# A change to a kernel

A Trainium2 kernel in raw Bass. Each change is traced through the code before it is run; then its result is given, and at the end why.

## The kernel

This version passes the check below. Parts that the changes do not touch are left out, as marked.

~~~python
from contextlib import ExitStack
from functools import partial
import concourse.bass as bass
from concourse import mybir
P = 128
CH = 4
SRC = CH
NB = 8
REL = 16
PARTS = 3
LN_EPS = 1e-5
SKIP = 1 << 20
SLOTS = 4
TYPE_TILES = 8
LINE_BLOCKS = 4
GATHER_SLOTS = 4
OUT_LAG = 5
UNIT = 4
LEAD = 5
PAIR = 2
LATE = 8
COEF_SLOTS = 3
MASK_TILES = 14
ALU = mybir.AluOpType
ACT = mybir.ActivationFunctionType
F32 = mybir.dt.float32
BF16 = mybir.dt.bfloat16
I32 = mybir.dt.int32
U32 = mybir.dt.uint32
U8 = mybir.dt.uint8
AX_X = mybir.AxisListType.X
def need(eng, sem, count):
    if isinstance(count, int) and count <= 0:
        return
    eng.wait_ge(sem, count)
class Chain:
    def __init__(self, eng, sem):
        self.eng, self.sem, self.count = eng, sem, 0
    def mark(self, ins):
        ins.then_inc(self.sem, 1)
        self.count += 1
        return self.count
    def need(self, at):
        self.eng.wait_ge(self.sem, at)
    def link(self, ins):
        self.need(self.mark(ins))
def gnn_kernel(nc, x, src_cols, dst_cols, dst_next_cols, dst_rows, dst_prev_rows, type_line,
               weight_cols, pool_w, pool_b, ln_pool_g, ln_pool_b, final_w, final_b, ln_final_g, ln_final_b,
               coeff_raw, weight, comp, bias, out):
    N, D = x.shape
    TILES = src_cols.shape[1]
    EP = TILES * P
    ROWS = CH * P
    DENSE = -(-N // ROWS)
    TAIL = (N - (DENSE - 1) * ROWS) // CH
    EDGE = -(-TILES // CH)
    GROUPS = DENSE + EDGE
    LAST_TILES = TILES - (EDGE - 1) * CH
    PAIRS = TILES // PAIR
    BLOCKS = -(-TILES // TYPE_TILES)
    LINES = -(-BLOCKS // LINE_BLOCKS)
    LINE_STEP = EDGE // 6
    TYPE_STEP = GROUPS - 13
    EDGE_ORDER = DENSE + 6
    DEGREES = TYPE_STEP - 2
    assert TILES % MASK_TILES == 0
    assert DENSE == TILES and D == P and (N - (DENSE - 1) * ROWS) % CH == 0 and TILES % PAIR == 0
    LAST_A = GROUPS + 6
    UNITS = -(-TILES // UNIT)
    LAST_C = UNITS + 2
    x1_table = nc.dram_tensor("x1_table", [N, D], F32).ap()
    mask_line = nc.dram_tensor("mask_line", [1, TILES * P], U8).ap()
    x_dst_table = nc.dram_tensor("x_dst_table", [P, TILES * D], F32).ap()
    coef_line = nc.dram_tensor("coef_line", [TILES, NB, P], F32).ap()
    with ExitStack() as ctx:
        def sb(name, shape, dt=F32):
            return ctx.enter_context(nc.sbuf_tensor(name, shape, dt))
        def sem(name):
            return ctx.enter_context(nc.semaphore(name))
        ident = sb("ident", [P, P])
        part_id = sb("part_id", [P, 1])
        row_mean = sb("row_mean", [P, 16])
        w_cen = sb("w_cen", [P, 12, D])
        vec_raw = sb("vec_raw", [P, 7, D])
        vec_cen = sb("vec_cen", [P, 3, D])
        bias3 = sb("bias3", [PARTS, CH * D], BF16)
        pool_bias3 = sb("pool_bias3", [PARTS, D], BF16)
        edge_beta3 = sb("edge_beta3", [PARTS, D], BF16)
        ones3 = sb("ones3", [PARTS, P], BF16)
        comp_blocks = sb("comp_blocks", [P, TYPE_TILES * NB])
        rel_row = sb("rel_row", [P, REL])
        types_i = sb("types_i", [TILES, P], I32)
        types_f = sb("types_f", [TILES, P])
        part_mask = sb("part_mask", [P, 2, PARTS])
        one = sb("one", [P, 1])
        ones_sq = sb("ones_sq", [P, P])
        soft = sb("soft", [P, 7])
        src_i = sb("src_i", [P, TILES], I32)
        dst_i = sb("dst_i", [P, TILES], I32)
        dst_n = sb("dst_n", [P, TILES], I32)
        scat_i = sb("scat_i", [P, TILES], I32)
        same_next = sb("same_next", [P, TILES])
        e_scale = sb("e_scale", [P, TILES])
        e_weight = sb("e_weight", [P, TILES])
        inv_deg = sb("inv_deg", [P, TILES])
        same_prev = sb("same_prev", [P, EP], U8)
        coefs = sb("coefs", [P, COEF_SLOTS, PAIR, NB, P])
        d_cur = sb("d_cur", [TILES, P], I32)
        d_prev = sb("d_prev", [TILES, P], I32)
        carry = sb("carry", [1, 3, P])
        carry_col = sb("carry_col", [TILES, 1])
        same_rows = sb("same_rows", [TILES, P], U8)
        rows = sb("rows", [P, SLOTS, CH + 1, D])
        x_dst = sb("x_dst", [P, SLOTS, D])
        xT = sb("xT", [P, 2, CH + 1, D])
        pooled = sb("pooled", [P, 2, D])
        work = sb("work", [P, 8 * CH, D])
        agg_now = sb("agg_now", [P, 2, CH, D])
        outb = sb("outb", [P, 2, CH, D])
        junk = sb("junk", [P, 2 * CH + 1, D], BF16)
        bn = sb("bn", [P, CH, 6])
        st = sb("st", [P, 8, 3 * CH + 1])
        power = sb("power", [P, 2, 2, 3 * CH + 1])
        agg_all = sb("agg_all", [P, EDGE * CH, D])
        y_root = sb("y_root", [P, EDGE * CH * D])
        w_raw = y_root[:, 0:12 * D].rearrange("p (w d) -> p w d", w=12)
        zero = pooled[:, 0, :]
        x1 = work[:, 0:2 * CH, :].rearrange("p (b c) d -> p b c d", b=2)
        x1T = work[:, 2 * CH:4 * CH, :].rearrange("p (b c) d -> p b c d", b=2)
        hn = work[:, 4 * CH:8 * CH, :].rearrange("p (b c) d -> p b c d", b=4)
        agg_line = agg_all[:, :, :].rearrange("p t d -> p (t d)")
        onehot = y_root[:, (EDGE - 4) * CH * D:(EDGE - 4) * CH * D + TILES * REL]
        onehot_t = x_dst[:, :, :].rearrange("p s d -> p (s d)")
        line_rows = outb[0:TYPE_TILES * NB, :, :, :].rearrange("p b c d -> p b (c d)")
        def bias_rows(k, n):
            return y_root[0:PARTS, (12 + 2 * k) * D:(12 + 2 * k + n) * D].rearrange("p (v d) -> p v d", v=n)
        def bias_halves(k, n):
            return y_root[0:PARTS, (20 + k) * D:(20 + k) * D + n * D // 2].bitcast(BF16).rearrange("p (v d) -> p v d", v=n)
        gathered = rows[:, :, :, :].rearrange("p s c d -> p (s c) d")
        out_tiles = work[:, 2 * UNIT:2 * UNIT + SLOTS * UNIT, :]
        seg = agg_now[0:TILES, :, :, :].rearrange("p b c d -> p (b c) d")
        prod = agg_all[:, 0:2 * NB * UNIT, :].rearrange("p (b m t) d -> p b m t d", b=2, m=NB)
        sums = agg_now[:, :, 0:UNIT, :]
        y_rows = work[:, 0:2 * UNIT, :].rearrange("p (b t) d -> p b t d", b=2)
        ps = ctx.enter_context(nc.psum_tensor("ps", [P, 8, 512], F32))
        def banks(a, n):
            return ps[:, a:a + n, :].rearrange("p b n -> p (b n)")
        XT, H = banks(0, 2), [banks(2, 1), banks(3, 1)]
        VT, HE, PT = banks(4, 1), ps[:, 5, 0:D], ps[:, 5, D:2 * D]
        Y = [banks(6, 1), banks(7, 1)]
        HALF = NB // 2
        DT = banks(1, 1)
        GT, GX, MT, ST = banks(4, 1), [banks(k, 1) for k in (4, 5, 0, 1)], [banks(2, 1), banks(3, 1)], [banks(6, 1), banks(7, 1)]
        TY = banks(5, 1)
        names = ("first_in", "pool_in", "rest_in", "coeff_in", "e_weight_in", "vectors_in", "bases_in", "rows_of_dst_in", "index_in", "edges_in", "mask_made", "mask_stored",
                 "types_in", "comp_in", "types_cast", "types_t", "onehot_made", "onehot_pe", "onehot_copied", "line_pe", "line_made", "const_ready", "ident_ready", "scat_ready",
                 "setup_dve", "bases_dve", "soft_dve", "soft_act", "pe_a", "act_a", "pe_b", "pe_e", "act_h", "dve_q", "act_q", "dve_m",
                 "dve_t", "dve_te", "pool_b", "beta_ready", "act_e", "scaled", "e_ready", "dve_v", "dve_x", "act_x", "dve_o", "pe_c", "pe_cp", "act_c", "dve_scan", "pe_d",
                 "act_y", "act_o", "dve_own", "deg_dve", "deg_pe", "root_centred", "col_sums", "root_ready", "c_own", "pe_g", "act_g",
                 "dve_prod", "pe_m", "dve_y", "dve_sum", "pe_s", "dve_r", "act_r", "act_out")
        S = {n: sem(n) for n in names}
        def sems(name, n):
            return [sem(f"{name}{j}") for j in range(n)]
        rows_in, dst_in, src_in = sems("rows_in", SLOTS), sems("dst_in", SLOTS), sems("src_in", SLOTS)
        dst_stored = sems("dst_stored", SLOTS)
        x1_stored, x1_scattered, out_stored = sems("x1_stored", 2), sems("x1_scattered", LEAD), sems("out_stored", 2)
        x1_in, out_scattered = sems("x1_in", GATHER_SLOTS), sems("out_scattered", SLOTS)
        line_stored, coefs_in = sems("line_stored", LINES), sems("coefs_in", COEF_SLOTS)
        masks_in = sems("masks_in", TILES // MASK_TILES)
        full = (DENSE - 1) * ROWS
        x_groups, x1_groups, out_groups = (
            t[0:full, :].rearrange("(g p c) d -> g p (c d)", p=P, c=CH) for t in (x, x1_table, out))
        x_tail, x1_tail, out_tail = (t[full:N, :].rearrange("(p c) d -> p (c d)", c=CH) for t in (x, x1_table, out))
        W_TOP, W_POOL, W_BOT, W_ROOT, W_BASE = 0, 1, 2, 3, 4
        GAM_F, BET_F, GAM_P, BET_P = 3, 4, 5, 6
        N_CONST = 9
        X1_ACT = CH - 1
        def tiles_in(q):
            return min(UNIT, TILES - q * UNIT)
        def products_upto(q, h, j):
            pairs = tiles_in(q) // PAIR
            return q * (UNIT // PAIR) * 2 + h * pairs + j + 1
        def line_of(c, k):
            r, rest = divmod(c - TYPE_STEP - 2 - k, LINE_STEP)
            return r if rest == 0 and 0 <= r < LINES else None
        def blocks_of(r):
            return range(r * LINE_BLOCKS, min((r + 1) * LINE_BLOCKS, BLOCKS))
        def tiles_of(block):
            return min(TYPE_TILES, TILES - block * TYPE_TILES)
        RES, TOP, ROOT, EDG = 0, CH, 2 * CH, 3 * CH
        def cols(a, b):
            return slice(a * D, b * D)
        def is_group(c, k):
            return 0 <= c - k < GROUPS
        def is_dense(c, k):
            return 0 <= c - k < DENSE
        def is_tile(c, k):
            return 0 <= c - LATE - k < TILES
        def since(c, first, every):
            assert (c - first) % every == 0
            return (c - first) // every
        def x1_tile(g, m):
            return x1[:, g % 2, m, :] if g < DENSE else agg_all[:, (g - DENSE) * CH + m, :]
        block = ctx.enter_context(nc.Block(no_gpsimd_drain=True))
        @block.sync
        def _(sp):
            def load(c):
                g, slot = c, c % SLOTS
                flat = rows[:, slot, 0:CH, :].rearrange("p c d -> p (c d)")
                if c == DENSE - 1:
                    into, of = flat[0:TAIL], x_tail
                elif c < DENSE:
                    into, of = flat, x_groups[g]
                elif c == GROUPS - 1:
                    into, of = flat[:, 0:LAST_TILES * D], x_dst_table[:, (g - DENSE) * CH * D:TILES * D]
                else:
                    into, of = flat, x_dst_table[:, bass.ds((g - DENSE) * CH * D, CH * D)]
                sp.dma_start(into, of).then_inc(rows_in[slot], 16)
            sp.dma_start(w_raw[:, W_TOP, :], final_w[0:D, :]).then_inc(S["first_in"], 16)
            load(0)
            load(1)
            for w, ap in ((W_BOT, final_w[D:2 * D, :]), (W_ROOT, weight[NB])):
                sp.dma_start(w_raw[:, w, :], ap).then_inc(S["rest_in"], 16)
            load(2)
            for tile, ap in ((d_cur, dst_rows), (d_prev, dst_prev_rows)):
                sp.dma_start(tile[:, :], ap).then_inc(S["rows_of_dst_in"], 16)
            load(3)
            sp.dma_start(w_raw[:, W_POOL, :], pool_w).then_inc(S["pool_in"], 16)
            def coef_load(q):
                r = q * PAIR // (TYPE_TILES * LINE_BLOCKS)
                sp.wait_ge(line_stored[r], 16 * len(blocks_of(r)))
                used = q - COEF_SLOTS
                if used >= 0:
                    sp.wait_ge(S["dve_prod"], products_upto(used * PAIR // UNIT, 1, used % (UNIT // PAIR)))
                sp.dma_start(coefs[:, q % COEF_SLOTS, :, :, :].rearrange("p t b e -> p (t b e)"),
                             coef_line[q * PAIR:(q + 1) * PAIR].rearrange("(o t) b e -> o (t b e)", o=1)
                             .broadcast_to([P, PAIR * NB * P])).then_inc(coefs_in[q % COEF_SLOTS], 16)
            def step(s):
                c = s
                b = c % 2
                if c == 2:
                    sp.wait_ge(S["mask_made"], 1)
                    sp.dma_start(mask_line.rearrange("o (t e) -> (o t) e", e=P), same_rows[:, :]).then_inc(S["mask_stored"], 16)
                if c == 4:
                    sp.wait_ge(S["mask_stored"], 16)
                k = c - 4
                if 0 <= k < 2 * len(masks_in) and k % 2 == 0:
                    part = slice(k // 2 * MASK_TILES * P, (k // 2 + 1) * MASK_TILES * P)
                    sp.dma_start(same_prev[:, part], mask_line[:, part].broadcast_to([P, MASK_TILES * P])) \
                        .then_inc(masks_in[k // 2], 16)
                if is_tile(c, 0):
                    t = c - LATE
                    slot = t % SLOTS
                    sp.wait_ge(dst_in[slot], 16 * (t // SLOTS + 1))
                    sp.dma_start(x_dst_table[:, bass.ds(t * D, D)], x_dst[:, slot, :]).then_inc(dst_stored[slot], 16)
                if DENSE <= c + 1 < GROUPS:
                    tiles = min((c + 2 - DENSE) * CH, TILES)
                    for j in range(SLOTS):
                        sp.wait_ge(dst_stored[j], 16 * len(range(j, tiles, SLOTS)))
                if is_group(c, -1) and c + 1 >= SLOTS:
                    sp.wait_ge(S["dve_v"], s - 2)
                    load(c + 1)
                if c == 24:
                    sp.dma_start(w_cen[:, W_BASE:W_BASE + NB, :], weight[0:NB].rearrange("b k n -> k b n")) \
                        .then_inc(S["bases_in"], 16)
                if c == 26:
                    sp.dma_start(types_i[:, :], type_line.rearrange("o (t e) -> (o t) e", e=P)) \
                        .then_inc(S["types_in"], 16)
                    sp.wait_ge(S["const_ready"], N_CONST)
                if 28 <= c < 28 + TYPE_TILES:
                    k = c - 28
                    sp.dma_start(comp_blocks[k * REL:(k + 1) * REL, k * NB:(k + 1) * NB], comp) \
                        .then_inc(S["comp_in"], 16)
                if is_dense(c, 4):
                    sp.wait_ge(S["act_x"], s - 3)
                    sp.wait_ge(S["dve_x"], s - 3)
                    b_ = x1[:, b, :, :].rearrange("p c d -> p (c d)")
                    tail = c - 4 == DENSE - 1
                    sp.dma_start(x1_tail if tail else x1_groups[s - 4], b_[0:TAIL] if tail else b_) \
                        .then_inc(x1_stored[b], 16)
                if is_dense(c, 7):
                    sp.wait_ge(S["dve_o"], s - 6)
                    b_ = outb[:, b, :, :].rearrange("p c d -> p (c d)")
                    tail = c - 7 == DENSE - 1
                    sp.dma_start(out_tail if tail else out_groups[s - 7], b_[0:TAIL] if tail else b_) \
                        .then_inc(out_stored[b], 16)
                r = line_of(c, 3)
                if r is not None:
                    sp.wait_ge(S["line_made"], r + 1)
                    for j, k in enumerate(blocks_of(r)):
                        n = tiles_of(k)
                        sp.dma_start(coef_line[k * TYPE_TILES:k * TYPE_TILES + n].rearrange("t b e -> (t b) e"),
                                     line_rows[0:n * NB, r % 2, j * P:(j + 1) * P]).then_inc(line_stored[r], 16)
                if 0 <= c - TYPE_STEP - 10 < COEF_SLOTS:
                    coef_load(c - TYPE_STEP - 10)
            for s in range(LAST_A + 1):
                step(s)
            for q in range(COEF_SLOTS, PAIRS):
                coef_load(q)
        @block.gpsimd
        def _(pool):
            for tile, ap in ((src_i, src_cols), (dst_i, dst_cols)):
                pool.dma_start(tile[:, :], ap).then_inc(S["index_in"], 16)
            pool.memset(zero[:, :], 0.0).then_inc(S["const_ready"], 1)
            pool.memset(one[:, :], 1.0).then_inc(S["const_ready"], 1)
            pool.memset(ones3[:, :], 1.0).then_inc(S["const_ready"], 1)
            pool.memset(ones_sq[:, :], 1.0).then_inc(S["const_ready"], 1)
            pool.iota(part_id[:, :], [[0, 1]], base=0, channel_multiplier=1,
                      allow_small_or_imprecise_dtypes=True).then_inc(S["const_ready"], 1)
            pool.memset(agg_all[:, TILES:EDGE * CH, :], 0.0).then_inc(S["const_ready"], 1)
            pool.memset(carry[:, :, :], 0.0).then_inc(S["const_ready"], 1)
            pool.memset(comp_blocks[:, :], 0.0).then_inc(S["const_ready"], 1)
            pool.iota(rel_row[:, :], [[1, REL]], base=0, channel_multiplier=0,
                      allow_small_or_imprecise_dtypes=True).then_inc(S["const_ready"], 1)
            pool.wait_ge(S["const_ready"], N_CONST)
            pool.affine_select(out=ident[:, :], in_=zero[:, :], compare_op=ALU.not_equal, fill=1.0, base=0,
                               pattern=[[-1, P]], channel_multiplier=1).then_inc(S["ident_ready"], 1)
            pool.wait_ge(S["index_in"], 16 * 2)
            last_node = pool.to_reg(N - 1)
            def indirect(*args):
                return pool.indirect_dma_start(*args, bounds_check=last_node, oob_is_err=False)
            def by(columns, t):
                return bass.IndirectOffsetOnAxis(ap=columns[:, t:t + 1].bitcast(U32), axis=0)
            def gather(rows_of, table, columns, t):
                return pool.indirect_dma_start(rows_of, None, table, by(columns, t))
            def gather_src(t):
                slot = t % SLOTS
                gather(rows[:, slot, SRC, :], x[:, :], src_i, t).then_inc(src_in[slot], 16)
            def gather_dst(t):
                slot = t % SLOTS
                indirect(x_dst[:, slot, :], None, x[:, :], by(dst_i, t)).then_inc(dst_in[slot], 16)
            def scale_src(t):
                slot = t % SLOTS
                pool.wait_ge(src_in[slot], 16 * (t // SLOTS + 1))
                r = rows[:, slot, SRC, :]
                pool.tensor_tensor(r, r, e_scale[:, t:t + 1].broadcast_to([P, D]), ALU.mult).then_inc(S["scaled"], 1)
            def step(s):
                b = s % 2
                if s == 3:
                    pool.wait_ge(S["vectors_in"], 16 * 4)
                if is_dense(s, 3):
                    pool.wait_ge(S["dve_t"], s - 2)
                    h = hn[:, (s - 3) % SLOTS, :, :]
                    pool.tensor_tensor(h, h, vec_raw[:, BET_F:BET_F + 1, :].broadcast_to([P, CH, D]),
                                       ALU.add).then_inc(S["pool_b"], 1)
                if is_tile(s, -3):
                    t = s + 3 - LATE
                    if t >= SLOTS:
                        pool.wait_ge(dst_stored[t % SLOTS], 16 * since(t, t % SLOTS, SLOTS))
                    gather_dst(t)
                    need(pool, S["pe_a"], s)
                    gather_src(t)
                if is_tile(s, -1):
                    if s + 1 == LATE:
                        pool.wait_ge(S["e_ready"], 1)
                    scale_src(s + 1 - LATE)
                if is_group(s, 4) and not is_dense(s, 4):
                    d = s - 4 - DENSE
                    n = LAST_TILES if s - 4 == GROUPS - 1 else CH
                    if d == 0:
                        pool.wait_ge(S["scat_ready"], 1)
                        for j in range(2):
                            pool.wait_ge(x1_stored[j], 16 * (DENSE // 2))
                    pool.wait_ge(S["act_x"], s - 3)
                    pool.wait_ge(S["dve_x"], s - 3)
                    for m in range(n):
                        indirect(x1_table[:, :], by(scat_i, d * CH + m), x1_tile(s - 4, m), None) \
                            .then_inc(x1_scattered[d % LEAD], 16)
            for s in range(LAST_A + 1):
                step(s)
            for j in range(LEAD):
                tiles = sum(min(CH, TILES - d * CH) for d in range(j, EDGE, LEAD))
                pool.wait_ge(x1_scattered[j], 16 * tiles)
            for j in range(2):
                pool.wait_ge(out_stored[j], 16 * (DENSE // 2))
            def gather_x1(q):
                slot = q % GATHER_SLOTS
                for n in range(tiles_in(q)):
                    gather(gathered[:, slot * UNIT + n, :], x1_table[:, :], src_i, q * UNIT + n) \
                        .then_inc(x1_in[slot], 16)
            for q in range(GATHER_SLOTS - 1):
                gather_x1(q)
            def step_c(s):
                ahead, done = s + GATHER_SLOTS - 1, s - OUT_LAG
                if ahead < UNITS:
                    need(pool, S["pe_g"], s)
                    gather_x1(ahead)
                if 0 <= done < UNITS:
                    pool.wait_ge(S["act_out"], done + 1)
                    for n in range(tiles_in(done)):
                        indirect(out[:, :], by(scat_i, done * UNIT + n), out_tiles[:, done % SLOTS * UNIT + n, :], None) \
                            .then_inc(out_scattered[done % SLOTS], 16)
            for s in range(UNITS + OUT_LAG):
                step_c(s)
            for j in range(SLOTS):
                pool.wait_ge(out_scattered[j], 16 * sum(tiles_in(q) for q in range(j, UNITS, SLOTS)))
        @block.tensor
        def _(pe):
            pe.wait_ge(S["ident_ready"], 1)
            pe.wait_ge(S["const_ready"], N_CONST)
            def step(s):
                c = s
                slot, b = c % SLOTS, c % 2
                if c == 5:
                    pe.wait_ge(S["root_ready"], 1)
                def turned():
                    if is_group(c, 5):
                        pe.wait_ge(S["act_x"], s - 4)
                        pe.wait_ge(S["dve_x"], s - 4)
                        need(pe, S["act_c"], s - 5)
                        for m in range(CH):
                            last = pe.transpose(VT[:, cols(m, m + 1)], x1_tile(c - 5, m), ident[:, :])
                        last.then_inc(S["pe_c"], 1)
                def rooted():
                    if is_group(c, 6):
                        pe.wait_ge(S["act_c"], s - 5)
                        if is_dense(c, 8):
                            pe.wait_ge(S["dve_o"], s - 7)
                        elif c >= 8:
                            pe.wait_ge(S["act_o"], s - 7 - DENSE)
                        for m in range(CH):
                            last = pe.matmul(Y[b][:, cols(m, m + 1)], x1T[:, b, m, :], w_cen[:, W_ROOT, :],
                                             start=True, stop=True, skip_group_check=True)
                        last.then_inc(S["pe_d"], 1)
# ... lines 425 to 427 left out
                if is_group(c, 0):
                    need(pe, S["act_a"], s)
                    pe.wait_ge(rows_in[slot], 16 * since(c + SLOTS, slot, SLOTS))
                    if is_tile(c, 0):
                        pe.wait_ge(S["scaled"], s + 1 - LATE)
                    for m in range(CH + 1 if is_tile(c, 0) else CH):
                        last = pe.transpose(XT[:, cols(m, m + 1)], rows[:, slot, m, :], ident[:, :])
                    last.then_inc(S["pe_a"], 1)
                if c == 1:
                    pe.wait_ge(S["setup_dve"], 1)
                if is_group(c, 1):
# ... lines 439 to 443 left out
                    if not is_dense(c, 1):
                        pe.wait_ge(S["dve_scan"], min((c - DENSE) * CH + 1, TILES))
                    pe.matmul(H[1 - b], ones3[:, :], bias3[:, :], start=True, stop=False, skip_group_check=True)
                    for m in range(CH):
# ... lines 448 to 478 left out
                r = line_of(c, 0)
                if r is not None:
                    pe.wait_ge(S["onehot_made"], 1)
                    need(pe, S["line_made"], r)
# ... lines 483 to 487 left out
                r = line_of(c, 2)
                if r is not None:
                    pe.wait_ge(S["onehot_copied"], r + 1)
                    pe.wait_ge(S["comp_in"], 16 * TYPE_TILES)
# ... lines 492 to 497 left out
            def ends():
                pe.wait_ge(S["deg_dve"], 1)
                pe.matmul(DT[0:1, 0:TILES], seg[:, 1, P - 1:P], ident[0:TILES, 0:TILES], start=True, stop=True)
                pe.matmul(DT[0:1, P:P + TILES], seg[:, 2, P - 1:P], ident[0:TILES, 0:TILES], start=True, stop=True) \
                    .then_inc(S["deg_pe"], 1)
            def carries():
                pe.wait_ge(S["deg_dve"], 2)
                pe.matmul(DT[0:TILES, 0:1], carry[0:1, 2, 0:TILES], one[0:1, 0:1], start=True, stop=True) \
                    .then_inc(S["deg_pe"], 1)
            def to_columns():
                pe.wait_ge(S["deg_dve"], 3)
                pe.transpose(DT[:, 0:TILES], seg[:, 4, :], ident[0:TILES, 0:TILES]).then_inc(S["deg_pe"], 1)
            def root_column_sums():
                pe.wait_ge(S["root_centred"], 1)
                pe.matmul(GT[:, 0:D], ones_sq[:, :], w_cen[:, W_ROOT, :], start=True, stop=True) \
                    .then_inc(S["col_sums"], 1)
# ... lines 514 to 523 left out
            def turned_rows(q):
                slot = q % GATHER_SLOTS
                bank = GX[q % len(GX)]
                if q >= len(GX):
                    pe.wait_ge(S["dve_prod"], products_upto(q - len(GX), 1, UNIT // PAIR - 1))
                pe.wait_ge(x1_in[slot], 16 * UNIT * (q // GATHER_SLOTS) + 16 * tiles_in(q))
                for n in range(tiles_in(q)):
                    last = pe.transpose(bank[:, cols(n, n + 1)], gathered[:, slot * UNIT + n, :], ident[:, :])
                last.then_inc(S["pe_g"], 1)
# ... lines 533 to 557 left out
        def _(act):
            vectors = (final_b, bias, pool_b, ln_final_g, ln_final_b, ln_pool_g, ln_pool_b)
            def vector_in(v, landed):
                act.dma_start(vec_raw[:, v, :], vectors[v].broadcast_to([P, D])).then_inc(landed, 16)
# ... lines 562 to 570 left out
            def softplus():
                act.wait_ge(S["soft_dve"], 1)
                nc.scalar.activation(soft[:, 2:3], soft[:, 1:2], ACT.Exp, scale=-1.0).then_inc(S["soft_act"], 1)
                act.wait_ge(S["soft_act"], 1)
                nc.scalar.activation(soft[:, 3:4], soft[:, 2:3], ACT.Ln, bias=1.0).then_inc(S["soft_act"], 1)
                nc.scalar.activation(soft[:, 6:7], soft[:, 2:3], ACT.Sqrt)
            def later_loads():
                act.dma_start(dst_n[:, :], dst_next_cols).then_inc(S["edges_in"], 16)
            def step(s):
                c = s
                b = c % 2
                def squared(bank, kind):
                    for m in range(CH):
                        last = nc.scalar.activation(junk[:, kind * CH + m, :], bank[:, cols(m, m + 1)], ACT.Square,
                                                    accum_out=power[:, b, 1, TOP + kind * CH + m:TOP + kind * CH + m + 1])
                    return last
                def turned():
                    if is_group(c, 5):
                        act.wait_ge(S["pe_c"], s - 4)
                        need(act, S["pe_d"], s - 6)
                        nc.scalar.add(x1T[:, 1 - b, :, :].rearrange("p c d -> p (c d)"), VT, 1.0).then_inc(S["act_c"], 1)
                def roots():
                    if 2 <= c <= GROUPS + 3:
                        act.wait_ge(S["dve_q"], s - 1)
                        if is_group(c, 5):
                            act.wait_ge(S["act_x"], s - 4)
                        nc.scalar.activation(st[:, 7, :], st[:, 6, :], ACT.Sqrt, scale=float(D)).then_inc(S["act_q"], 1)
                def rooted():
                    if is_dense(c, 6):
                        act.wait_ge(S["pe_d"], s - 5)
                        squared(Y[b], 1).then_inc(S["act_y"], 1)
                    elif is_group(c, 6):
                        act.wait_ge(S["pe_d"], s - 5)
                        if c - 6 - DENSE == EDGE - 4:
                            act.wait_ge(S["onehot_pe"], LINES)
                        nc.scalar.copy(y_root[:, bass.ds((s - 6 - DENSE) * CH * D, CH * D)], Y[b]) \
                            .then_inc(S["act_o"], 1)
# ... lines 608 to 622 left out
                def squares():
                    if is_group(c, 1):
                        act.wait_ge(S["pe_b"], s)
                        squared(H[1 - b], 0).then_inc(S["act_h"], 1)
                    if is_tile(c, 1):
                        act.wait_ge(S["pe_e"], s - LATE)
                        nc.scalar.activation(junk[:, 2 * CH, :], HE, ACT.Square, accum_out=power[:, b, 1, EDG:EDG + 1]) \
                            .then_inc(S["act_e"], 1)
                def rows_turned():
                    if is_group(c, 0):
                        act.wait_ge(S["pe_a"], s + 1)
                        need(act, S["pe_b"], s - 1)
                        if is_tile(c, 2):
                            act.wait_ge(S["pe_e"], s - LATE - 1)
                        n = CH + 1 if is_tile(c, 0) else CH
                        nc.scalar.copy(xT[:, b, 0:n, :].rearrange("p c d -> p (c d)"), XT[:, cols(0, n)]) \
                            .then_inc(S["act_a"], 1)
# ... lines 640 to 653 left out
                r = line_of(c, 3)
                if r is not None:
                    act.wait_ge(S["line_pe"], r + 1)
                    if r == 0:
# ... lines 658 to 669 left out
            def step_c(s):
                c = s
                if 0 <= c - 3 < UNITS:
                    q = c - 3
                    act.wait_ge(S["dve_r"], q + 1)
                    need(act, S["act_out"], q)
                    nc.scalar.activation(st[:, 7, 0:UNIT], st[:, 6, 0:UNIT], ACT.Sqrt, scale=float(D)).then_inc(S["act_r"], 1)
                    act.wait_ge(S["act_r"], q + 1)
                    if q >= SLOTS:
                        act.wait_ge(out_scattered[q % SLOTS], 16 * UNIT * (q // SLOTS))
                    for n in range(tiles_in(q)):
                        last = nc.scalar.activation(out_tiles[:, q % SLOTS * UNIT + n, :], y_rows[:, q % 2, n, :],
                                                    ACT.Copy, scale=st[:, 7, n:n + 1])
                    last.then_inc(S["act_out"], 1)
# ... lines 684 to 686 left out
        def _(dve):
            own = Chain(dve, S["dve_own"])
            own.mark(dve.memset(bn[:, :, :], 0.0))
            own.mark(dve.memset(power[:, :, :, :], 0.0))
            own.mark(dve.memset(st[:, :, :], 0.0))
            def centre(to, of, mean):
                n = to.shape[1]
                own.link(dve.tensor_reduce(mean, of, AX_X, ALU.add))
                own.link(dve.tensor_scalar(mean, mean, 1.0 / D, None, ALU.mult))
                own.mark(dve.tensor_tensor(to, of, mean.unsqueeze(2).broadcast_to([P, n, D]), ALU.subtract))
            dve.wait_ge(S["const_ready"], N_CONST)
            for k in (1, 2):
                own.mark(dve.tensor_scalar(part_mask[:, 0, k:k + 1], part_id[:, :], float(k), -1.0, ALU.is_ge, ALU.mult))
            def split_bias(n):
                whole, less, last = (bias_rows(k, n) for k in range(3))
                high, mid = (bias_halves(k, n) for k in range(2))
                own.link(dve.tensor_copy(high, whole))
                own.link(dve.scalar_tensor_tensor(less, high, part_mask[0:PARTS, 0, 1:2], whole, ALU.mult, ALU.add))
                own.link(dve.tensor_copy(mid, less))
                own.link(dve.scalar_tensor_tensor(last, mid, part_mask[0:PARTS, 0, 2:3], less, ALU.mult, ALU.add))
                return last
            dve.wait_ge(S["coeff_in"], 16)
            own.link(dve.tensor_scalar(soft[:, 4:5], soft[:, 0:1], -1.0, None, ALU.mult))
            dve.tensor_tensor(soft[:, 1:2], soft[:, 0:1], soft[:, 4:5], ALU.max).then_inc(S["soft_dve"], 1)
            dve.wait_ge(S["first_in"], 16 * 2)
            centre(vec_cen[:, 0:1, :], vec_raw[:, 0:1, :], row_mean[:, 12:13])
            centre(w_cen[:, 0:1, :], w_raw[:, 0:1, :], row_mean[:, 0:1])
            own.link(dve.tensor_copy(bias_rows(0, 1)[:, 0, :], vec_cen[0:PARTS, 0, :]))
            dve.tensor_copy(bias3[:, :].rearrange("p (c d) -> p c d", c=CH), split_bias(1).broadcast_to([PARTS, CH, D])) \
                .then_inc(S["setup_dve"], 1)
            def edge_scale():
                dve.wait_ge(S["soft_act"], 2)
                dve.wait_ge(S["e_weight_in"], 16)
                own.link(dve.tensor_scalar(soft[:, 5:6], soft[:, 0:1], 0.0, soft[:, 3:4], ALU.max, ALU.add))
                dve.tensor_scalar(e_scale[:, :], e_weight[:, :], soft[:, 5:6], 1.0, ALU.mult, ALU.add) \
                    .then_inc(S["e_ready"], 1)
            def mask():
                dve.wait_ge(S["rows_of_dst_in"], 16 * 2)
                dve.tensor_tensor(same_rows[:, :], d_cur[:, :], d_prev[:, :], ALU.is_equal).then_inc(S["mask_made"], 1)
            def pool_bias():
                centre(vec_cen[:, 2:3, :], vec_raw[:, 2:3, :], row_mean[:, 14:15])
                own.need(own.count)
                own.link(dve.tensor_copy(bias_rows(0, 1)[:, 0, :], vec_cen[0:PARTS, 2, :]))
            def pool_bias_split():
                dve.tensor_copy(pool_bias3[:, :], split_bias(1)[:, 0, :]).then_inc(S["setup_dve"], 1)
            def pool_weights():
                dve.wait_ge(S["pool_in"], 16 * 2)
                own.link(dve.tensor_reduce(row_mean[:, 1:2], w_raw[:, 1:2, :], AX_X, ALU.add))
                own.link(dve.tensor_scalar(row_mean[:, 1:2], row_mean[:, 1:2], 1.0 / D, None, ALU.mult))
                dve.tensor_tensor(w_cen[:, 1:2, :], w_raw[:, 1:2, :], row_mean[:, 1:2].unsqueeze(2).broadcast_to([P, 1, D]),
                                  ALU.subtract).then_inc(S["setup_dve"], 1)
            same, pos, run, deg = (seg[:, k, :] for k in (0, 1, 2, 3))
            def runs_in_rows():
                own.link(dve.tensor_tensor(same, d_cur[:, :], d_prev[:, :], ALU.is_equal))
                own.mark(dve.tensor_tensor_scan(run, same, same, 1.0, ALU.mult, ALU.min))
                own.link(dve.tensor_copy(deg, same))
                own.link(dve.memset(deg[:, 0:1], 0.0))
                dve.tensor_tensor_scan(pos, deg, deg, 0.0, ALU.mult, ALU.add).then_inc(S["deg_dve"], 1)
            def bottom_and_root():
                dve.wait_ge(S["rest_in"], 16 * 3)
                dve.wait_ge(S["ident_ready"], 1)
                own.link(dve.tensor_tensor(w_raw[:, W_ROOT, :], w_raw[:, W_ROOT, :], ident[:, :], ALU.add))
                centre(vec_cen[:, 1:2, :], vec_raw[:, 1:2, :], row_mean[:, 13:14])
                own.link(dve.tensor_reduce(row_mean[:, W_BOT:W_ROOT + 1], w_raw[:, W_BOT:W_ROOT + 1, :], AX_X, ALU.add))
                own.link(dve.tensor_scalar(row_mean[:, W_BOT:W_ROOT + 1], row_mean[:, W_BOT:W_ROOT + 1], 1.0 / D, None,
                                           ALU.mult))
                dve.tensor_tensor(w_cen[:, W_BOT:W_ROOT + 1, :], w_raw[:, W_BOT:W_ROOT + 1, :],
                                  row_mean[:, W_BOT:W_ROOT + 1].unsqueeze(2).broadcast_to([P, 2, D]),
                                  ALU.subtract).then_inc(S["root_centred"], 1)
            def root_with_bias():
                dve.wait_ge(S["col_sums"], 1)
                root = w_cen[:, W_ROOT, :]
                own.link(dve.scalar_tensor_tensor(root, GT[:, 0:D], -1.0 / D, root, ALU.mult, ALU.add))
                dve.scalar_tensor_tensor(root, vec_cen[:, 1, :], 1.0 / D, root, ALU.mult, ALU.add) \
                    .then_inc(S["root_ready"], 1)
            def edge_beta():
                own.link(dve.tensor_copy(bias_rows(0, 1)[:, 0, :], vec_raw[0:PARTS, BET_P, :]))
                dve.tensor_copy(edge_beta3[:, :], split_bias(1)[:, 0, :]).then_inc(S["beta_ready"], 1)
            def tile_ends():
                dve.wait_ge(S["deg_pe"], 1)
                own.mark(dve.tensor_scalar(carry[:, 0, 0:TILES], DT[0:1, 0:TILES], 1.0, None, ALU.add))
                own.link(dve.tensor_copy(carry[:, 1, 0:TILES], DT[0:1, P:P + TILES]))
                dve.tensor_tensor_scan(carry[:, 2, 1:TILES], carry[:, 1, 0:TILES - 1], carry[:, 0, 0:TILES - 1], 0.0,
                                       ALU.mult, ALU.add).then_inc(S["deg_dve"], 1)
            def inverse_degrees():
                dve.wait_ge(S["deg_pe"], 2)
                own.link(dve.tensor_copy(carry_col[:, :], DT[0:TILES, 0:1]))
                own.link(dve.scalar_tensor_tensor(pos, run, carry_col[:, 0:1], pos, ALU.mult, ALU.add))
                own.link(dve.tensor_scalar(deg, pos, 1.0, None, ALU.add))
                dve.reciprocal(seg[:, 4, :], deg).then_inc(S["deg_dve"], 1)
            def degree_columns():
                dve.wait_ge(S["deg_pe"], 3)
                dve.tensor_copy(inv_deg[:, :], DT[:, 0:TILES]).then_inc(S["deg_dve"], 1)
            def scatter_rows():
                dve.wait_ge(S["index_in"], 16 * 2)
                dve.wait_ge(S["edges_in"], 16)
                own.link(dve.tensor_tensor(same_next[:, :], dst_i[:, :], dst_n[:, :], ALU.is_equal))
                dve.scalar_tensor_tensor(scat_i[:, :], same_next[:, :], float(SKIP), dst_i[:, :],
                                         ALU.mult, ALU.add).then_inc(S["scat_ready"], 1)
            def bases(a, b):
                dve.wait_ge(S["bases_in"], 16)
                some = w_cen[:, W_BASE + a:W_BASE + b, :]
                centre(some, some, row_mean[:, 4 + a:4 + b])
            def edge_columns():
                pool_weights()
                scatter_rows()
            def root_and_scale():
                root_with_bias()
                edge_scale()
            def types_to_float():
                dve.wait_ge(S["types_in"], 16)
                dve.tensor_copy(types_f[:, :], types_i[:, :]).then_inc(S["types_cast"], 1)
            def one_hot():
                dve.wait_ge(S["types_t"], 1)
                dve.tensor_tensor(onehot.rearrange("p (t r) -> p t r", r=REL),
                                  TY[:, 0:TILES].unsqueeze(2).broadcast_to([P, TILES, REL]),
                                  rel_row[:, :].unsqueeze(1).broadcast_to([P, TILES, REL]), ALU.is_equal) \
                    .then_inc(S["onehot_made"], 1)
            def one_hot_rows(r):
                if r == 0:
                    for j in range(SLOTS):
                        dve.wait_ge(dst_stored[j], 16 * len(range(j, TILES, SLOTS)))
                dve.wait_ge(S["onehot_pe"], r + 1)
                need(dve, S["line_pe"], r)
                n = len(blocks_of(r)) * P
                k = tiles_of(blocks_of(r)[-1]) * REL
                dve.tensor_copy(onehot_t[0:k, 0:n], TY[0:k, 0:n]).then_inc(S["onehot_copied"], 1)
            def early():
                mask()
                bottom_and_root()
            def hot_and_degrees():
                one_hot()
                degree_columns()
# ... lines 820 to 824 left out
            def moments(a, b, par):
                halves = [bn[:, a:b, k:k + 2] for k in (1, 4)]
                at = own.mark(dve.tensor_tensor(st[:, 0, a:b], bn[:, a:b, 1], bn[:, a:b, 4], ALU.subtract))
                own.mark(dve.tensor_tensor(power[:, par, :, a:b].rearrange("p k m -> p m k"), *halves, ALU.add))
                return at
            def spread(a, b):
                return own.mark(dve.scalar_tensor_tensor(st[:, 2, a:b], st[:, 0, a:b], 0.25 * D, st[:, 0, a:b],
                                                         ALU.mult, ALU.mult))
            def variance(a, b, par):
                return own.mark(dve.scalar_tensor_tensor(st[:, 5, a:b], power[:, par, 1, a:b], D * LN_EPS, st[:, 2, a:b],
                                                         ALU.add, ALU.add))
            def step(s):
                c = s
# ... lines 838 to 841 left out
                def stats_of(m):
                    if fresh:
                        own.mark(dve.bn_stats(bn[:, RES + m, :], hn[:, (c - 3) % SLOTS, m, :]))
                if stats:
                    own.need(own.count)
                    if c > 4:
                        dve.wait_ge(S["dve_m"], min(s - 4, GROUPS))
                    first = moments(RES, TOP, 1 - b)
                    read_at = own.count
                def residual():
                    if fresh:
                        if is_dense(c, 3):
                            dve.wait_ge(S["pool_b"], s - 2)
                        h = hn[:, (c - 3) % SLOTS, :, :].rearrange("p c d -> p (c d)")
                        dve.scalar_tensor_tensor(h, h, 0.0,
                                                 rows[:, (c - 3) % SLOTS, 0:CH, :].rearrange("p c d -> p (c d)"),
                                                 ALU.max, ALU.add).then_inc(S["dve_v"], 1)
                residual()
                if stats:
                    own.need(first)
                    spread_at = spread(RES, TOP)
                def variances():
                    if not stats:
                        return
                    if is_group(c, 2):
                        dve.wait_ge(S["act_h"], s - 1)
                    if is_dense(c, 7):
                        dve.wait_ge(S["act_y"], s - 6)
                    if is_tile(c, 2):
                        dve.wait_ge(S["act_e"], s - LATE - 1)
                    own.need(spread_at)
                    return variance(RES, EDG + 1, 1 - b)
                def inverses(at):
                    if stats:
                        own.need(at)
                        dve.reciprocal(st[:, 6, :], st[:, 5, :]).then_inc(S["dve_q"], 1)
                def scanned():
                    if is_tile(c, 4):
                        t = c - LATE - 4
                        if t % MASK_TILES == 0:
                            dve.wait_ge(masks_in[t // MASK_TILES], 16)
                        dve.wait_ge(S["pe_cp"], t + 1)
                        need(dve, S["dve_scan"], t)
                        before = 0.0 if t == 0 else agg_line[:, bass.ds(t * P - 1, 1)]
                        dve.tensor_tensor_scan(agg_line[:, bass.ds(t * P, P)], same_prev[:, bass.ds(t * P, P)],
                                               PT, before, ALU.mult, ALU.max).then_inc(S["dve_scan"], 1)
                def means():
                    if stats:
                        dve.wait_ge(S["act_q"], s - 1)
                    if is_group(c, 4):
                        need(dve, S["act_x"], s - 4)
                        dve.scalar_tensor_tensor(st[:, 3, TOP:TOP + CH], power[:, 1 - b, 0, RES:TOP], -0.5, st[:, 7, RES:TOP],
                                                 ALU.mult, ALU.mult).then_inc(S["dve_m"], 1)
                def pooled_scaled():
                    if is_tile(c, 2):
                        need(dve, S["pe_cp"], s - LATE - 3)
                        dve.scalar_tensor_tensor(pooled[:, b, :], HE, st[:, 7, EDG:EDG + 1],
                                                 vec_raw[:, GAM_P, :], ALU.mult, ALU.mult).then_inc(S["dve_te"], 1)
                def scaled():
                    if is_group(c, 2):
                        for m in range(CH):
                            last = dve.scalar_tensor_tensor(hn[:, (c - 2) % SLOTS, m, :], H[b][:, cols(m, m + 1)],
                                                            st[:, 7, TOP + m:TOP + m + 1], vec_raw[:, GAM_F, :],
                                                            ALU.mult, ALU.mult)
                            if m < CH - 1:
                                own.mark(last)
                        last.then_inc(S["dve_t"], 1)
                def dense_out():
                    if is_dense(c, 7):
                        if c >= 9:
                            dve.wait_ge(out_stored[b], 16 * since(c, 8 - b, 2))
                        dve.tensor_tensor(outb[:, b, :, :], Y[1 - b].rearrange("p (c d) -> p c d", c=CH),
                                          st[:, 7, ROOT:ROOT + CH].unsqueeze(2).broadcast_to([P, CH, D]), ALU.mult) \
                            .then_inc(S["dve_o"], 1)
                def edge_beta_added():
                    if is_group(c, 2) and not is_dense(c, 2):
                        h = hn[:, (c - 2) % SLOTS, :, :]
                        dve.wait_ge(S["dve_t"], s - 1)
                        own.mark(dve.tensor_tensor(
                            h, h, vec_raw[:, BET_F:BET_F + 1, :].broadcast_to([P, CH, D]), ALU.add))
                def first_layer():
                    if is_group(c, 4):
# ... lines 924 to 930 left out
                        for m in range(X1_ACT, CH):
                            last = dve.scalar_tensor_tensor(x1_tile(c - 4, m), hn[:, (c - 4) % SLOTS, m, :],
                                                            st[:, 7, RES + m:RES + m + 1],
                                                            st[:, 3, TOP + m:TOP + m + 1].broadcast_to([P, D]),
                                                            ALU.mult, ALU.add)
                            if m < CH - 1:
                                own.mark(last)
                        last.then_inc(S["dve_x"], 1)
                def residual_ready():
                    if fresh:
                        own.need(read_at)
                        dve.wait_ge(S["dve_v"], s - 2)
# ... lines 943 to 1045 left out
def kernel(x, src, dst, edge_type_16, edge_weight, L0_gnn_pool_w, L0_gnn_pool_b, L0_gnn_ln_pool_g,
# ... lines 1047 to 1052 left out
    N, E = x.shape[0], src.shape[0]
    tiles = -(-E // P)
    def line(a, fill, extra=0):
        return np.concatenate([a, np.full(tiles * P + extra - E, fill, a.dtype)])
    def by_tile(a):
        return np.ascontiguousarray(a.reshape(tiles, P).T)
# ... lines 1059 to 1075 left out
    for name, a in arrays.items():
# ... lines 1077 to 1079 left out
        aps[name] = nc.dram_tensor(f"in_{name}", a.shape, mybir.dt.from_np(a.dtype), kind="ExternalInput").ap()
    aps["out"] = nc.dram_tensor("out_rows", x.shape, F32, kind="ExternalOutput").ap()
# ... lines 1082 to 1085 left out
~~~

## The check

Each version is built for the chip and then run in the instruction-level simulator with its race detector on. The run must end, and the outputs must be finite and agree with the reference within bounds. A version can fail by a data race, a semaphore race, a deadlock, NaN or inf, wrong values, a read of memory that it has not written, or a refusal by the build. The simulator fills memory that was never written with NaN and refuses most reads of bytes that still belong to an earlier tile.

## Change 1, to the kernel above

~~~diff
--- before.py
+++ after.py
@@ -68,7 +68,7 @@
     LAST_A = GROUPS + 6
     UNITS = -(-TILES // UNIT)
     LAST_C = UNITS + 2
-    x1_table = nc.dram_tensor("x1_table", [N, D], F32).ap()
+    x1_table = nc.dram_tensor("x1_table", [N + EP, D], F32).ap()
     mask_line = nc.dram_tensor("mask_line", [1, TILES * P], U8).ap()
     x_dst_table = nc.dram_tensor("x_dst_table", [P, TILES * D], F32).ap()
     coef_line = nc.dram_tensor("coef_line", [TILES, NB, P], F32).ap()
@@ -99,6 +99,8 @@
         dst_i = sb("dst_i", [P, TILES], I32)
         dst_n = sb("dst_n", [P, TILES], I32)
         scat_i = sb("scat_i", [P, TILES], I32)
+        scat_x = sb("scat_x", [P, TILES], I32)
+        spare_rows = sb("spare_rows", [P, TILES], I32)
         same_next = sb("same_next", [P, TILES])
         e_scale = sb("e_scale", [P, TILES])
         e_weight = sb("e_weight", [P, TILES])
@@ -173,7 +175,7 @@
         x_tail, x1_tail, out_tail = (t[full:N, :].rearrange("(p c) d -> p (c d)", c=CH) for t in (x, x1_table, out))
         W_TOP, W_POOL, W_BOT, W_ROOT, W_BASE = 0, 1, 2, 3, 4
         GAM_F, BET_F, GAM_P, BET_P = 3, 4, 5, 6
-        N_CONST = 9
+        N_CONST = 10
         X1_ACT = CH - 1
         def tiles_in(q):
             return min(UNIT, TILES - q * UNIT)
@@ -309,6 +311,7 @@
                       allow_small_or_imprecise_dtypes=True).then_inc(S["const_ready"], 1)
             pool.memset(agg_all[:, TILES:EDGE * CH, :], 0.0).then_inc(S["const_ready"], 1)
             pool.memset(carry[:, :, :], 0.0).then_inc(S["const_ready"], 1)
+            pool.iota(spare_rows[:, :], [[P, TILES]], base=N, channel_multiplier=1).then_inc(S["const_ready"], 1)
             pool.memset(comp_blocks[:, :], 0.0).then_inc(S["const_ready"], 1)
             pool.iota(rel_row[:, :], [[1, REL]], base=0, channel_multiplier=0,
                       allow_small_or_imprecise_dtypes=True).then_inc(S["const_ready"], 1)
@@ -364,7 +367,7 @@
                     pool.wait_ge(S["act_x"], s - 3)
                     pool.wait_ge(S["dve_x"], s - 3)
                     for m in range(n):
-                        indirect(x1_table[:, :], by(scat_i, d * CH + m), x1_tile(s - 4, m), None) \
+                        pool.indirect_dma_start(x1_table[:, :], by(scat_x, d * CH + m), x1_tile(s - 4, m), None) \
                             .then_inc(x1_scattered[d % LEAD], 16)
             for s in range(LAST_A + 1):
                 step(s)
@@ -376,7 +379,7 @@
             def gather_x1(q):
                 slot = q % GATHER_SLOTS
                 for n in range(tiles_in(q)):
-                    gather(gathered[:, slot * UNIT + n, :], x1_table[:, :], src_i, q * UNIT + n) \
+                    gather(gathered[:, slot * UNIT + n, :], x1_table[0:N, :], src_i, q * UNIT + n) \
                         .then_inc(x1_in[slot], 16)
             for q in range(GATHER_SLOTS - 1):
                 gather_x1(q)
@@ -781,8 +784,10 @@
                 dve.wait_ge(S["index_in"], 16 * 2)
                 dve.wait_ge(S["edges_in"], 16)
                 own.link(dve.tensor_tensor(same_next[:, :], dst_i[:, :], dst_n[:, :], ALU.is_equal))
-                dve.scalar_tensor_tensor(scat_i[:, :], same_next[:, :], float(SKIP), dst_i[:, :],
-                                         ALU.mult, ALU.add).then_inc(S["scat_ready"], 1)
+                own.link(dve.scalar_tensor_tensor(scat_i[:, :], same_next[:, :], float(SKIP), dst_i[:, :],
+                                                  ALU.mult, ALU.add))
+                dve.tensor_tensor(scat_x[:, :], scat_i[:, :], spare_rows[:, :], ALU.min) \
+                    .then_inc(S["scat_ready"], 1)
             def bases(a, b):
                 dve.wait_ge(S["bases_in"], 16)
                 some = w_cen[:, W_BASE + a:W_BASE + b, :]
~~~

### Trace

1. The hunks, in order.
- `x1_table` grows from `[N, D]` to `[N + EP, D]` in DRAM.
- Two SBUF tensors, `scat_x` and `spare_rows`, both `[P, TILES]` I32.
- `N_CONST` goes from 9 to 10, the target of the waits on `const_ready`.
- A new `pool.iota` fills `spare_rows` and increments `const_ready`.
- The x1 scatter uses `scat_x`, the whole enlarged table, and no `bounds_check` argument.
- `gather_x1` reads `x1_table[0:N, :]`.
- `scatter_rows` links the `scat_i` instruction through `own`, then a new `tensor_tensor` min writes `scat_x` and increments `scat_ready`.

2. Sizes. The shape numbers are not printed, but the assertions narrow them: `TILES % 14 == 0`, `DENSE == TILES`, and `seg` puts TILES on partitions, so TILES is at most 112 among multiples of 14 up to 128. A trial value is TILES = 98, which gives EP = 12544, EDGE = 25, LAST_TILES = 2, GROUPS = 123, and N between 49665 and 50176 (50000 is a natural value). The next steps use N = 50000 as a trial; only the ranges matter.

3. Does SBUF still hold the tensors? At TILES = 98, per partition in bytes:
- `agg_all` and `y_root`: 51200 each, 102400.
- `coefs` 24576, `work` 16384, `same_prev` 12544, `rows` 10240: 63744, running 166144.
- `w_cen` 6144, `xT` 5120, `agg_now` and `outb` 8192, `vec_raw` 3584, `vec_cen` 1536: 24576, running 190720.
- `junk` 2304, `x_dst` 2048, `pooled` 1024, `carry` 1536, eight old `[P, TILES]` columns 3136: 10048, running 200768.
- `ident`, `ones_sq`, `types_i`, `types_f`, `d_cur`, `d_prev`: 3072. `bias3` and three other bf16 rows: 1792. `comp_blocks` 256, `same_rows` 128, `st` 416, `power` 208, `bn` 96: 1104. Small ones (`part_id`, `row_mean`, `rel_row`, `part_mask`, `one`, `soft`, `carry_col`): 192. Running 206928.

The new tensors add 2 × 392 = 784, giving 207712. The Trainium skill's SBUF page puts about 208 KiB, 212992 bytes, as usable. About 5280 bytes remain, and rounding of some fifty tensors to 32 bytes would take less than 1.6 KB. A TILES of 112 would already overflow before the change, so 98 is the largest case. Space is no obstacle.

4. Does the count of `const_ready` meet 10? Increments on the Pool queue: `zero`, `one`, `ones3`, `ones_sq`, `part_id`, the `agg_all` tail, `carry`, `spare_rows`, `comp_blocks`, `rel_row`. That is ten. The waits in Pool, TensorE, VectorE and SP (at c == 26) all name `N_CONST`. All ten increments precede Pool's own wait and nothing before them waits, so no waiter can starve. A total of exactly ten also means that no wait can be met with the iota missing.

5. Iota values and legality. Pattern `[[P, TILES]]`, base N, channel multiplier 1: element (p, t) is N + 128t + p. First: N. Middle, p = 5, t = 50: N + 6405. Last, p = 127, t = 97: N + 12543 = N + EP - 1. Every value is distinct and inside the enlarged table. The output is int32 in SBUF, written by GpSimd, so the small-dtype allowance used for the float iotas is not needed.

6. Does the min read ready operands? `spare_rows` is written before `const_ready` reaches 10, and VectorE executes `dve.wait_ge(S["const_ready"], N_CONST)` near its start, ahead of any call of `scatter_rows`. `scat_i` is written by the instruction inside `own.link`, which marks its completion and then waits for that count. The Trainium skill warns that a same-engine read-after-write needs a semaphore; here it has one. `same_next` has the earlier link. All three are covered.

7. Does the additional `own` mark disturb later counts? `Chain.mark` returns a running Python count, and later uses take `own.count` or returned values (`first`, `spread_at`, `read_at`). The numbers shift together because VectorE is the sole incrementer. No printed constant names an `own` value.

8. Are the numbers exact? VectorE computes in fp32, exact below 2^24. An edge whose successor has another destination has scat_i = dst < N, and min(dst, N + 128t + p) = dst. Otherwise scat_i = dst + 1048576, above N + EP = 62544, and min gives the spare row. Example: dst = 49999, same_next = 1, t = 50, p = 5: min(1098575, 56405) = 56405. Both are small enough to be exact. Even a padding destination of SKIP gives 2097152, still exact, and min takes the spare row.

9. Padding edges. The fill value of `dst` is in the left-out lines of `kernel`. `gather_dst` keeps the bounds check, which suggests a fill beyond N - 1. For a fill at SKIP, all padding goes to distinct spare rows. A fill of N exactly could send a last padding edge to row N, edge 0's spare row, and a negative fill on that edge could escape the min. Neither is shown; those lines are left out and are not guessed at.

10. Is any target outside the table? Without `bounds_check=last_node`, indices are dst in [0, N) or N to N + EP - 1, given step 9. The destination is `x1_table[:, :]` with N + EP rows. `last_node` stays in use by `gather_dst` and the out scatter. Indirect DMA without a `bounds_check` argument already appears in `gather`.

11. Do two scatters write one row without order? Up to several scatters are in flight, and the DMA queue does not order them. A run of equal destinations has one final edge, whose row is dst; the remaining edges have their private rows. Dense rows are ordered earlier by `pool.wait_ge(x1_stored[j], 16 * (DENSE // 2))`: 49 stores each at TILES = 98, all stores. Those stores touch only `t[0:full]` and `t[full:N]`, so the spare part is untouched by them.

12. Are semaphore counts of the scatter unchanged? Each d still issues CH tiles (2 in the last group), each adding 16 to `x1_scattered[d % LEAD]`. For j = 0: d = 0, 5, 10, 15, 20 gives 20 tiles, 320. For j = 4: d = 4, 9, 14, 19 and 24 gives 18 tiles, 288. The printed final waits ask exactly that, so a completed count covers the written rows.

13. Does `gather_x1` read unwritten rows? `x1_table[0:N, :]` starts at offset 0 with the same row step. src indices address real nodes, all written by dense stores; spare rows are never read. The final scatter waits come before the first gather on Pool. The order holds.

14. Readers of `scat_i` in phase C. `by(scat_i, ...)` with the bounds check stays for `out`, which keeps N rows. Pool waited `scat_ready` at d == 0; that increment comes from the min, which VectorE issued after waiting for the completion of `scat_i`. Both tensors are therefore covered by one wait.

15. Weighing. The riskiest new access is the scatter through `scat_x` without `bounds_check=last_node`. It is closed by `ALU.min` against distinct rows below N + EP in a table of that height. Space, counts and ordering hold. What remains is the unseen padding value. The forecast is a pass.

Verdict before the run: it passes the check (chance of passing: 88 in 100).

### Result

The version passed the check. It also gave the right result on a Trainium2 chip.

## Why change 1 passed

A near version failed with a data race:

~~~text
RaceCondition: Single-core race (core 0)
WRITE(x1_table) without proper synchronization with prior op WRITE(x1_table) that updates x1_scattered0 to 16, but this WRITE only waited on x1_scattered0 >= 0. Both are SDMA packets (numbered per (queue, engine) ring, over the whole run, in the order their producers registered them): prior is packet #198 on SWDGE queue 0 (qPoolDynamic) engine 0; current is packet #199 on SWDGE queue 0 (qPoolDynamic) engine 0: same ring (engine 0), but no packet from #198 up to (not including) #199 carries DMB or WB, and a bit on the later packet itself orders nothing before it. Remedy: DMB or WB on the earlie [cut]
[cut]
~~~

From that version to this one (the hunks that bear on the fault; 2 others are left out):

~~~diff
--- before.py
+++ after.py
@@ -69,5 +69,5 @@
     UNITS = -(-TILES // UNIT)
     LAST_C = UNITS + 2
-    x1_table = nc.dram_tensor("x1_table", [N + P, D], F32).ap()
+    x1_table = nc.dram_tensor("x1_table", [N + EP, D], F32).ap()
     mask_line = nc.dram_tensor("mask_line", [1, TILES * P], U8).ap()
     x_dst_table = nc.dram_tensor("x_dst_table", [P, TILES * D], F32).ap()
@@ -101,5 +101,5 @@
         scat_i = sb("scat_i", [P, TILES], I32)
         scat_x = sb("scat_x", [P, TILES], I32)
-        spare_row = sb("spare_row", [P, 1])
+        spare_rows = sb("spare_rows", [P, TILES], I32)
         same_next = sb("same_next", [P, TILES])
         e_scale = sb("e_scale", [P, TILES])
@@ -312,4 +312,5 @@
             pool.memset(agg_all[:, TILES:EDGE * CH, :], 0.0).then_inc(S["const_ready"], 1)
             pool.memset(carry[:, :, :], 0.0).then_inc(S["const_ready"], 1)
+            pool.iota(spare_rows[:, :], [[P, TILES]], base=N, channel_multiplier=1).then_inc(S["const_ready"], 1)
             pool.memset(comp_blocks[:, :], 0.0).then_inc(S["const_ready"], 1)
             pool.iota(rel_row[:, :], [[1, REL]], base=0, channel_multiplier=0,
@@ -783,9 +784,8 @@
                 dve.wait_ge(S["index_in"], 16 * 2)
                 dve.wait_ge(S["edges_in"], 16)
-                own.mark(dve.tensor_scalar(spare_row[:, :], part_id[:, :], float(N), None, ALU.add))
                 own.link(dve.tensor_tensor(same_next[:, :], dst_i[:, :], dst_n[:, :], ALU.is_equal))
                 own.link(dve.scalar_tensor_tensor(scat_i[:, :], same_next[:, :], float(SKIP), dst_i[:, :],
                                                   ALU.mult, ALU.add))
-                dve.tensor_scalar(scat_x[:, :], scat_i[:, :], spare_row[:, 0:1], None, ALU.min) \
+                dve.tensor_tensor(scat_x[:, :], scat_i[:, :], spare_rows[:, :], ALU.min) \
                     .then_inc(S["scat_ready"], 1)
             def bases(a, b):
~~~

In the `x1_table` scatter, edges whose successor has the same destination no longer rely on the bounds check to be dropped. The `x1_table` scatter now writes every edge. It could most easily have broken where two unordered scatters name one row. `pool.iota(spare_rows[:, :], [[P, TILES]], base=N, channel_multiplier=1)` gives element (p, t) the row N + 128t + p, so each edge has its own, up to N + EP - 1 in the `[N + EP, D]` table. `ALU.min` picks that row when `SKIP` was added, and the destination otherwise.

The near version used `spare_row`, N + p, the same for every tile t, in a table of N + P rows. Two redundant edges on one partition in different tiles then wrote one row. Its message reports two `WRITE(x1_table)` on one ring, the prior raising `x1_scattered0` to 16 and the later having waited on `>= 0`; likely the first two tiles of d == 0, though the message names no tile.

The deciding rule is the message's, and the skill page on DMA agrees: two DMA writes on one queue are not ordered, so unwaited writes must be disjoint. Before the change, `bounds_check=last_node` dropped these edges. Spare rows are never gathered if `src_i` stays below N; harm from the near version on a chip is not run.

The trace in hindsight. Step 11 decided it, on step 5's distinct rows: "the remaining edges have their private rows". Step 2 is false in "at most 112 among multiples of 14 up to 128": 126 = 14 × 9 also fits. Step 3's SBUF sum recounts to 207712 bytes and excludes 112, hence 126, so 98 stands as the largest case.

Step 9 left the padding fill open. The pass settles it for the tested inputs only. Step 11's one final edge per destination assumes equal destinations are contiguous, and step 13's "src indices address real nodes" rests on left-out lines of `kernel`; both are guesses the run bore out.

To carry over. When a scatter that dropped redundant rows by bounds check is redirected to spare rows, check that every scatter in flight without a wait between has its own row, across tiles as well as across partitions.
